# A change to a kernel

A Trainium2 kernel in raw Bass. Each change is traced through the code before it is run; then its result is given, and at the end why.

## The inputs

The reference program's inputs, by name, type and shape:

~~~text
L0_attn_x: float32 [1, 2048, 128]
L0_attn_Wq: float32 [128, 128]
L0_attn_bq: float32 [128]
L0_attn_Wk: float32 [128, 128]
L0_attn_bk: float32 [128]
L0_attn_Wv: float32 [128, 128]
L0_attn_bv: float32 [128]
L0_attn_q_conv: float32 [128, 4]
L0_attn_k_conv: float32 [128, 4]
L0_attn_v_conv: float32 [128, 4]
L0_attn_Wa: float32 [128, 16]
L0_attn_ba: float32 [16]
L0_attn_Wb: float32 [128, 16]
L0_attn_bb: float32 [16]
L0_attn_Wg: float32 [128, 128]
L0_attn_bg: float32 [128]
L0_attn_gn_scale: float32 [128]
L0_attn_gn_bias: float32 [128]
L0_attn_Wo: float32 [128, 128]
L0_attn_bo: float32 [128]
L0_ffn_Wr1: float32 [128, 64]
L0_ffn_br1: float32 [64]
L0_ffn_ln_scale: float32 [64]
L0_ffn_ln_bias: float32 [64]
L0_ffn_Wr2: float32 [64, 8]
L0_ffn_br2: float32 [8]
L0_ffn_W1: float32 [8, 128, 1024]
L0_ffn_b1: float32 [8, 1024]
L0_ffn_W2: float32 [8, 512, 128]
L0_ffn_b2: float32 [8, 128]
L1_attn_ln1_scale: float32 [128]
L1_attn_ln1_bias: float32 [128]
L1_attn_Wq: float32 [128, 16, 8]
L1_attn_bq: float32 [16, 8]
L1_attn_Wk: float32 [128, 16, 8]
L1_attn_bk: float32 [16, 8]
L1_attn_Wv: float32 [128, 16, 8]
L1_attn_bv: float32 [16, 8]
L1_attn_Wo: float32 [16, 8, 128]
L1_attn_bo: float32 [128]
L1_attn_ln2_scale: float32 [128]
L1_attn_ln2_bias: float32 [128]
L1_attn_W1: float32 [128, 512]
L1_attn_b1: float32 [512]
L1_attn_W2: float32 [512, 128]
L1_attn_b2: float32 [128]
L1_ffn_Win: float32 [128, 64]
L1_ffn_bin_: float32 [64]
L1_ffn_W1: float32 [64, 16]
L1_ffn_b1: float32 [64, 16]
L1_ffn_W2: float32 [64, 16]
L1_ffn_b2: float32 [64]
L1_ffn_Wout: float32 [64, 128]
L1_ffn_bout: float32 [128]
L2_attn_wq: float32 [128, 128]
L2_attn_wk: float32 [128, 128]
L2_attn_wv: float32 [128, 128]
L2_attn_wgq: float32 [128, 64]
L2_attn_wgk: float32 [128, 64]
L2_attn_wgv: float32 [128, 64]
L2_attn_r_out_w: float32 [64, 128]
L2_attn_gate_local_w: float32 [16, 8]
L2_attn_gate_remote_w: float32 [16, 8]
L2_attn_w_out: float32 [128, 128]
L2_ffn_W_r: float32 [128, 128]
L2_ffn_W_k: float32 [128, 128]
L2_ffn_W_v: float32 [128, 128]
L2_ffn_mu_r: float32 [128]
L2_ffn_mu_k: float32 [128]
L3_attn_Wq: float32 [128, 1024]
L3_attn_Wkv: float32 [128, 2048]
L3_attn_Wo: float32 [1024, 128]
L3_attn_bo: float32 [128]
L3_ffn_attn_nw: float32 [128]
L3_ffn_attn_nb: float32 [128]
L3_ffn_wg: float32 [128, 8]
L3_ffn_inter_w: float32 [8, 128, 512]
L3_ffn_inter_b: float32 [8, 512]
L3_ffn_output_w: float32 [8, 512, 128]
L3_ffn_output_b: float32 [8, 128]
L3_ffn_res_inter_w: float32 [128, 512]
L3_ffn_res_inter_b: float32 [512]
L3_ffn_res_output_w: float32 [512, 128]
L3_ffn_res_output_b: float32 [128]
L3_ffn_res_coef: float32 [128, 2]
~~~

## The kernel

This version passes the check below. Parts that the changes do not touch are left out, as marked.

~~~python
import math
from contextlib import ExitStack, contextmanager
import concourse.bass as bass
from concourse import mybir
F32 = mybir.dt.float32
ALU = mybir.AluOpType
ACT = mybir.ActivationFunctionType
AX = mybir.AxisListType
ds = bass.ds
P = 128
TOK = 2048
CH = 512
NCH = TOK // CH
NT = TOK // P
HEADS, HD = 16, 8
# ... lines 16 to 19 left out
def sbuf(nc, name, shape):
    return nc.sbuf_tensor(f"{name}_{nc.next_id()}", shape, F32)
def psum(nc, name, shape):
    return nc.psum_tensor(f"{name}_{nc.next_id()}", shape, F32)
def cs(c):
    return slice(c * CH, (c + 1) * CH)
@contextmanager
def stage(nc, *signals):
    sems = [nc.alloc_semaphore(f"{name}_{nc.next_id()}") for name in signals]
    with nc.Block() as block:
        yield (block, *sems)
    nc.clear_and_free_semaphores(sems)
    nc.all_engine_barrier()
# ... lines 33 to 45 left out
    at, n = {}, 0
# ... lines 47 to 49 left out
        at[name] = n
        n += rows
    return at, -(-n // P)
def constants(nc, m, inp, alloc, x_dram):
    at, tiles = row_of_vectors()
    m.at = at
    m.ident = alloc("ident", [P, P])
# ... lines 57 to 65 left out
    m.col = lambda name, i=0, n=P: m.cols[0:n, at[name] + i:at[name] + i + 1]
    with ExitStack() as own:
        rows = own.enter_context(sbuf(nc, "vector_rows", [P, tiles, P]))
        turned = own.enter_context(psum(nc, "vectors_turned", [P, tiles, CH]))
        with stage(nc, "rows_zeroed", "ones_set", "shaped", "rows_loaded", "vectors_turned", "cols_ready",
# ... lines 71 to 102 left out
            def load(eng, names):
                for name in names:
                    tile, r = divmod(at[name], P)
                    src = inp[name]
                    if len(src.shape) == 2:
                        src = src.rearrange("a b -> (a b)")
# ... lines 109 to 112 left out
            def _(sp):
                sp.dma_start(m.xn[:].rearrange("p (n f) -> p n f", f=P), x_dram.rearrange("b (n p) f -> p (b n) f", p=P)).then_inc(x_loaded, 16)
                sp.wait_ge(rows_zeroed, 1)
                load(sp, list(VECTORS)[0::2])
                sp.wait_ge(x_loaded, 16)
            @block.scalar
            def _(act):
                act.wait_ge(rows_zeroed, 1)
                load(act, list(VECTORS)[1::2])
# ... lines 122 to 133 left out
            def _(pe):
                pe.wait_ge(shaped, 6)
                pe.wait_ge(rows_loaded, 16 * len(VECTORS))
                for t in range(tiles):
                    pe.transpose(turned[:, t, 0:P], rows[:, t, :], m.ident[:]).then_inc(vectors_turned, 1)
def turn_in(nc, m):
    with ExitStack() as own:
        ps = own.enter_context(psum(nc, "x_turned", [P, NCH, CH]))
        with stage(nc, "x_turned", "xT_ready") as (block, x_turned, xT_ready):
            @block.tensor
            def _(pe):
                for n in range(NT):
                    c, k = divmod(n, CH // P)
                    pe.transpose(ps[:, c, k * P:(k + 1) * P], m.xn[:, n * P:(n + 1) * P], m.ident[:]).then_inc(x_turned, 1)
            @block.vector
            def _(dve):
                for c in range(NCH):
                    dve.wait_ge(x_turned, (c + 1) * (CH // P))
                    dve.tensor_copy(m.x[:, cs(c)], ps[:, c, :]).then_inc(xT_ready, 1)
# ... lines 153 to 155 left out
        ps = own.enter_context(psum(nc, "y_turned", [P, NCH, CH]))
        with stage(nc, "y_turned", "y_copied", "y_stored") as (block, y_turned, y_copied, y_stored):
            @block.tensor
            def _(pe):
                for n in range(NT):
                    c, k = divmod(n, CH // P)
                    pe.transpose(ps[:, c, k * P:(k + 1) * P], m.x[:, n * P:(n + 1) * P], m.ident[:]).then_inc(y_turned, 1)
            @block.vector
            def _(dve):
                dve.wait_ge(r.gathered, 16 * NT)
                for n in range(NT):
                    c, k = divmod(n, CH // P)
                    dve.wait_ge(y_turned, (c + 1) * (CH // P))
                    dve.scalar_tensor_tensor(out=xtm[:, n, :], in0=r.moe[:, n, :], scalar=r.weight[:, n:n + 1],
                                             in1=ps[:, c, k * P:(k + 1) * P], op0=ALU.mult, op1=ALU.add).then_inc(y_copied, 1)
            @block.sync
            def _(sp):
                out = out_dram.rearrange("b (n p) f -> p (b n) f", p=P)
                for c in range(NCH):
                    sp.wait_ge(y_copied, 4 * c + 4)
                    sp.dma_start(out[:, 4 * c:4 * c + 4, :], xtm[:, 4 * c:4 * c + 4, :]).then_inc(y_stored, 16)
                sp.wait_ge(y_stored, 16 * NCH)
def layernorm(nc, m, src, dst, eps, width=P, scale=None, bias=None, after=None, loads=()):
# ... lines 179 to 190 left out
            def _(sp):
                for tile, source in loads:
                    sp.dma_start(tile, source).then_inc(loaded, 16)
                if loads:
                    sp.wait_ge(loaded, 16 * len(loads))
            @block.tensor
            def _(pe):
                for c in range(NCH):
                    pe.matmul(mean[w, c, :], m.mean_w[w, w], src[w, cs(c)], start=True, stop=True).then_inc(mean_ready, 1)
                for c in range(NCH):
                    pe.wait_ge(squared, c + 1)
                    pe.matmul(var[w, c, :], m.mean_w[w, w], work[w, cs(c)], start=True, stop=True).then_inc(var_ready, 1)
# ... lines 203 to 233 left out
def load_all(nc, loads):
    with stage(nc, "loaded") as (block, loaded):
        @block.sync
        def _(sp):
            for dst, src in loads[0::2]:
                sp.dma_start(dst, src).then_inc(loaded, 16)
            sp.wait_ge(loaded, 16 * len(loads))
        @block.scalar
        def _(act):
            for dst, src in loads[1::2]:
                act.dma_start(dst, src).then_inc(loaded, 16)
# ... lines 245 to 247 left out
SEG = 32
NSEG = TOK // SEG
PAIRS = SEG // 2
# ... lines 251 to 299 left out
            def _(sp):
                sp.wait_ge(zero_set, 1)
                sp.dma_start(r.slots.rearrange("(n p) f -> p n f", p=P), zero[:].unsqueeze(1).to_broadcast([P, 2 * TILES, ROW]))\
                  .then_inc(r.zeroed, 16)
                sp.wait_ge(r.zeroed, 16)
# ... lines 305 to 447 left out
        ps = own.enter_context(psum(nc, "proj", [P, 2, 4, CH]))
# ... lines 449 to 461 left out
            def _(pool):
                pool.wait_ge(r.zeroed, 16)
                for i in range(2 * NT):
                    k, n = divmod(i, NT)
                    pool.indirect_dma_start(out=r.slots, out_offset=bass.IndirectOffsetOnAxis(ap=r.slot[:, i:i + 1], axis=0),
                                            in_=r.rows[:, k, n, :], in_offset=None, bounds_check=TILES * TILE - 1,
                                            oob_is_err=False).then_inc(r.scattered, 16)
# ... lines 469 to 583 left out
JG = 8
NJG = NSEG // JG
LAG = 14
# ... lines 587 to 589 left out
def l0_recur(nc, m, r, w1, w2):
    with ExitStack() as own:
# ... lines 592 to 608 left out
        tps = own.enter_context(psum(nc, "slots_turned", [P, CH]))
# ... lines 610 to 613 left out
        with stage(nc, "z_set", "qa_ready", "bd_ready", "us_ready", "os_ready", "zs_ready", "zks_ready", "az_ready",
# ... lines 615 to 626 left out
            heads = m.head_ones[:].rearrange("p (h e) -> p h e", e=HD).unsqueeze(1).to_broadcast([P, JG, HEADS, HD])
# ... lines 628 to 942 left out
def l0_output(nc, m, inp, r):
    with ExitStack() as own:
        sb = lambda name, shape: own.enter_context(sbuf(nc, name, shape))
        wo = sb("w_o", [P, P])
# ... lines 947 to 949 left out
        ps = own.enter_context(psum(nc, "group_sums", [P, CH]))
# ... lines 951 to 954 left out
            def _(act):
                act.activation(sq[:], r.o[:], ACT.Square, accum_out=st[:, 1:2]).then_inc(summed, 1)
                act.wait_ge(chain, 5)
                act.activation(st[:, 4:5], st[:, 4:5], ACT.Sqrt).then_inc(std_ready, 1)
# ... lines 959 to 1005 left out
            def _(pe):
                for c in range(NCH):
                    pe.matmul(ps[:, c, :], wr1[:], m.xn[:, cs(c)], start=True, stop=True).then_inc(up, 1)
            @block.scalar
            def _(act):
                for c in range(NCH):
                    act.wait_ge(up, c + 1)
                    act.activation(h[:, cs(c)], ps[:, c, :], ACT.Identity, bias=m.col("L0_ffn_br1", 0, R)).then_inc(biased, 1)
# ... lines 1014 to 1020 left out
        r.gate, r.wo, r.Z = sb("r_gate", [P, TOK]), sb("r_wo", [P, 2, TOK]), sb("r_Z", [P, 2, HD, NSEG])
# ... lines 1022 to 1043 left out
def layer3_moe(nc, m, inp, r):
    with ExitStack() as own:
# ... lines 1046 to 1048 left out
        disp = nc.dram_tensor(f"dispatched_{nc.next_id()}", [SLOTS, P], F32, kind="Internal").ap()
# ... lines 1050 to 1086 left out
            def _(sp):
                sp.dma_start(w1x[:], inp["L3_ffn_inter_w"].rearrange("e p f -> p e f")).then_inc(loaded, 16)
                sp.wait_ge(const_set, 1)
                sp.dma_start(disp.rearrange("(n p) f -> p n f", p=P), r.moe[:]).then_inc(zeroed, 16)
                sp.dma_start(w2x[:], inp["L3_ffn_output_w"].rearrange("e (t p) n -> p e t n", p=P)).then_inc(loaded, 16)
                sp.dma_start(b2x[:], inp["L3_ffn_output_b"].partition_broadcast(P)).then_inc(loaded, 16)
# ... lines 1093 to 1222 left out
def moe_experts(nc, m, r, disp, w1, w2, b2, loaded, scattered):
    with ExitStack() as own:
# ... lines 1225 to 1229 left out
        tps = own.enter_context(psum(nc, "slots_turned", [P, 2, CH]))
        ups = own.enter_context(psum(nc, "expert_up", [P, 2, FT, CAP]))
        dps = own.enter_context(psum(nc, "expert_down", [P, 2, CH]))
        with stage(nc, "rows0", "rows1", "rows2", "rows3", "turned", "features", "up", "hidden", "down", "biased") as (
# ... lines 1234 to 1236 left out
            def _(sp):
                sp.wait_ge(scattered, 16 * NT)
                src = disp.rearrange("(n p) f -> p n f", p=P)
# ... lines 1240 to 1279 left out
            def _(act):
                for e in range(EXPERTS):
                    if e >= 2:
                        act.wait_ge(down, e - 1)
                    for f in range(FT):
                        act.wait_ge(up, e * FT + f // 2 * 2 + 2)
                        act.activation(hid[:, e % 2, f, :], ups[:, e % 2, f, :], ACT.Gelu_apprx_tanh,
                                       bias=m.col("L3_ffn_inter_b", e * FT + f)).then_inc(hidden, 1)
# ... lines 1288 to 1354 left out
            def _(pool):
                for c in range(NCH):
                    pool.tensor_tensor(m.x[:, cs(c)], m.x[:, cs(c)], base[:, cs(c)], ALU.add).then_inc(based, 1)
# ... lines 1358 to 1383 left out
def layer1_attention(nc, m, inp):
    KEPS = 1e-3
    with ExitStack() as own:
        sb = lambda name, shape: own.enter_context(sbuf(nc, name, shape))
        y, q, xres = sb("l1_y", [P, TOK]), sb("phi_q", [P, TOK]), sb("x_res", [P, TOK])
        wq, wkv, wo, bkv = sb("w_q", [P, P]), sb("w_kv", [P, 2 * P]), sb("w_o", [P, P]), sb("b_kv", [1, 2 * P])
# ... lines 1390 to 1430 left out
                def _(act):
                    for c in range(NCH):
                        act.wait_ge(q_logits, c + 1)
                        act.activation(q[:, cs(c)], qps[:, c, :], ACT.Relu, bias=m.col("L1_attn_bq")).then_inc(q_biased, 1)
# ... lines 1435 to 1456 left out
        with ExitStack() as inner:
            num = inner.enter_context(psum(nc, "numerator", [P, 2, CH]))
            den = inner.enter_context(psum(nc, "denominator", [P, 2, CH]))
            ops = inner.enter_context(psum(nc, "attn_proj", [P, 2, CH]))
            with stage(nc, "num_ready", "den_ready", "logged", "inverted", "attn_ready", "projected", "res_ready", "res_biased") as (
                    block, num_ready, den_ready, logged, inverted, attn_ready, projected, res_ready, res_biased):
                @block.tensor
                def _(pe):
                    def project(c):
                        pe.wait_ge(attn_ready, c + 1)
                        if c >= 2:
                            pe.wait_ge(res_ready, c - 1)
                        pe.matmul(ops[:, c % 2, :], wo[:], q[:, cs(c)], start=True, stop=True).then_inc(projected, 1)
# ... lines 1470 to 1478 left out
                def _(act):
                    act.preload_act_table_set(LN_EXP)
                    for c in range(NCH):
                        act.wait_ge(den_ready, c + 1)
                        act.activation(inv[:, c, :], den[:, c % 2, :], ACT.Ln).then_inc(logged, 1)
                        act.wait_ge(logged, c + 1)
                        act.activation(inv[:, c, :], inv[:, c, :], ACT.Exp, scale=-1.0).then_inc(inverted, 1)
# ... lines 1486 to 1501 left out
        w.inp, w.out = sb("w_in", [P, 2, 2, w.U]), sb("w_out", [P, 2, P])
# ... lines 1503 to 1524 left out
        ps = own.enter_context(psum(nc, "rk", [P, 4, CH]))
# ... lines 1526 to 1549 left out
            def _(act):
                for c in range(NCH):
                    act.wait_ge(r_logits, c + 1)
                    act.activation(rr[:, cs(c)], ps[:, c % 2, :], ACT.Sigmoid).then_inc(r_ready, 1)
                    act.wait_ge(k_logits, c + 1)
                    act.activation(kk[:, cs(c)], ps[:, 2 + c % 2, :], ACT.Relu).then_inc(k_relu, 1)
                    act.wait_ge(k_relu, c + 1)
                    act.activation(kk[:, cs(c)], kk[:, cs(c)], ACT.Square).then_inc(k_ready, 1)
            @block.gpsimd
            def _(pool):
                pool.memset(prev[:, 0:1], 0.0).then_inc(zeroed, 1)
                pool.tensor_copy(prev[:, 1:TOK], m.xn[:, 0:TOK - 1]).then_inc(prev_ready, 1)
                for c in range(NCH):
                    pool.wait_ge(gated, c + 1)
                    pool.tensor_tensor(m.x[:, cs(c)], m.x[:, cs(c)], rr[:, cs(c)], ALU.add).then_inc(added, 1)
# ... lines 1565 to 1586 left out
def l2_window(nc, m, inp, r):
# ... lines 1588 to 1590 left out
    with ExitStack() as own:
# ... lines 1592 to 1596 left out
        wv = sb("w_v", [P, P])
# ... lines 1598 to 1606 left out
        tps = own.enter_context(psum(nc, "window_turned", [P, 2, CH]))
        ops = own.enter_context(psum(nc, "window_out", [P, 2, CH]))
# ... lines 1609 to 1792 left out
def l2_latent(nc, m, inp, r):
# ... lines 1794 to 1796 left out
    with ExitStack() as own:
# ... lines 1798 to 1813 left out
        tps = own.enter_context(psum(nc, "latent_turned", [P, 2, CH]))
        rps = own.enter_context(psum(nc, "latent_out", [P, 2, CH]))
        with stage(nc, "mask_set", "pooled", "kv_raw", "blocks", "q_raw", "q_ready", "scored", "shifted", "maxed",
# ... lines 1817 to 1849 left out
            def _(pe):
# ... lines 1851 to 1855 left out
                def project(n):
                    if not before(n, 1):
                        pe.wait_ge(q_ready, n)
                    pe.matmul(qps[:, 0:P], wg[:, 0:2, :].rearrange("p a n -> p (a n)"), tile(m.xn, n), start=True, stop=True).then_inc(q_raw, 1)
# ... lines 1860 to 1889 left out
            def _(act):
# ... lines 1891 to 1895 left out
                def exp(n, k):
                    act.wait_ge(less_max, n + 1)
                    act.activation(x[:, k], x[:, k], ACT.Exp).then_inc(exped, 1)
                def body(n, k):
# ... lines 1900 to 1904 left out
                    act.wait_ge(turned, n + 1)
                    if not before(n, 2):
                        act.wait_ge(out_raw, n - 1)
                    act.activation(pt[:, par].rearrange("p a n -> p (a n)"), tps[:, par, :], ACT.Copy).then_inc(pt_ready, 1)
# ... lines 1909 to 1914 left out
            def _(dve):
# ... lines 1916 to 1936 left out
                def front(n, k):
                    par = k % 2
                    if not before(n, 4):
                        dve.wait_ge(turned, n - 3)
# ... lines 1941 to 1947 left out
                def middle(n, k):
                    dve.wait_ge(exped, n + 1)
# ... lines 1950 to 1968 left out
def layer2_attention(nc, m, inp):
    with ExitStack() as own:
# ... lines 1971 to 1978 left out
        with ExitStack() as inner:
            r.k = inner.enter_context(sbuf(nc, "l2_k", [P, TOK]))
            with psum(nc, "qk_proj", [P, 2, NCH, CH]) as ps, stage(nc, "q_raw", "k_raw", "q_ready", "k_ready", "gates") as (
                    block, q_raw, k_raw, q_ready, k_ready, gates):
                @block.tensor
                def _(pe):
                    for c in range(NCH):
                        pe.matmul(ps[:, 0, c, :], w[:, 0, :], m.xn[:, cs(c)], start=True, stop=True).then_inc(q_raw, 1)
                        pe.matmul(ps[:, 1, c, :], w[:, 1, :], m.xn[:, cs(c)], start=True, stop=True).then_inc(k_raw, 1)
                @block.scalar
                def _(act):
                    for c in range(NCH):
                        act.wait_ge(q_raw, c + 1)
                        act.activation(r.q[:, cs(c)], ps[:, 0, c, :], ACT.Copy).then_inc(q_ready, 1)
                @block.vector
                def _(dve):
                    for i, name in enumerate(("L2_attn_gate_local_w", "L2_attn_gate_remote_w")):
                        dve.tensor_scalar(gate_w[:, i, :], m.head_ones[:], m.col(name), None, ALU.mult).then_inc(gates, 1)
                    for c in range(NCH):
                        dve.wait_ge(k_raw, c + 1)
                        dve.tensor_copy(r.k[:, cs(c)], ps[:, 1, c, :]).then_inc(k_ready, 1)
# ... lines 2000 to 2004 left out
        ops = own.enter_context(psum(nc, "l2_out", [P, 2, CH]))
        with stage(nc, "logits", "gated", "rem_raw", "local_scaled", "rem_scaled", "mixed", "projected", "added") as (
                block, logits, gated, rem_raw, local_scaled, rem_scaled, mixed, projected, added):
            @block.tensor
            def _(pe):
                def project(c):
                    pe.wait_ge(mixed, c + 1)
                    if c >= 2:
                        pe.wait_ge(added, c - 1)
                    pe.matmul(ops[:, c % 2, :], w[:, 2, :], r.local[:, cs(c)], start=True, stop=True).then_inc(projected, 1)
# ... lines 2015 to 2025 left out
            def _(act):
                for c in range(NCH):
                    if c >= 2:
                        act.wait_ge(mixed, c - 1)
                    for i in range(2):
                        act.wait_ge(logits, 2 * c + i + 1)
                        act.activation(gate[:, i, c % 2, :], gps[:, i, c % 2, :], ACT.Sigmoid).then_inc(gated, 1)
            @block.vector
            def _(dve):
                def add(c):
                    dve.wait_ge(projected, c + 1)
                    dve.tensor_tensor(m.x[:, cs(c)], ops[:, c % 2, :], m.x[:, cs(c)], ALU.add).then_inc(added, 1)
# ... lines 2038 to 2058 left out
def layer3_attention(nc, m, inp, r):
    H, DH = 16, 64
    SCALE, EPS = DH ** -0.5, 1e-8
    LIFT = 2.0 ** 14
    VW = 2 * DH + 1
    PAIRS = NT // 2
    LAG = 2
    ORDER = [NT - 1 - p // 2 if p % 2 == 0 else p // 2 for p in range(NT)]
    BLOCKS = NT + 1
# ... lines 2068 to 2071 left out
    UBANK, OBANK = 6, 7
# ... lines 2073 to 2087 left out
    NEXP = exps_before(NT)
# ... lines 2089 to 2096 left out
    def heads(eng, prologue, head, epilogue):
        prologue(lambda per_head, k, ahead=0: per_head * (ahead - 1) + k)
        def pair(i, first, last):
            for par in range(2):
                head(lambda per_head, k, ahead=0: i * (2 * per_head) + (par + ahead) * per_head + k,
                     par, i, first and par == 0, last and par == 1)
        for i in range(H // 2):
            pair(i, i == 0, i == H // 2 - 1)
        epilogue(lambda per_head, k, ahead=0: H * per_head + ahead * per_head + k)
    def heads_in_line(prologue, head, epilogue):
        prologue(lambda per_head, k, ahead=0: per_head * (ahead - 1) + k)
        for h in range(H):
            head(lambda per_head, k, ahead=0: (h + ahead) * per_head + k, h % 2, h, h == 0, h == H - 1)
        epilogue(lambda per_head, k, ahead=0: H * per_head + ahead * per_head + k)
    def shift(at, par, p, n=NT):
        d = p // n
        return (lambda per_head, k, ahead=0: at(per_head, k, ahead + d)), (par if d == 0 else 1 - par), p % n
# ... lines 2114 to 2119 stand in the diff
            v_all = o_all[:].bitcast(F16)
            qs2, kh2, kl2 = (sb(n, [P, 2, TOK], F16) for n in ("q_pair", "k_high", "k_low"))
            v2 = sb("v_pair", [P, 2, NT, VW + 1], F16)
            p32 = sb("p", [P, 2, BLOCKS, P])
            ph, pl = sb("p_high", [P, 2, BLOCKS, P], F16), sb("p_low", [P, 2, BLOCKS, P], F16)
            pTh, pTl = sb("pT_high", [P, 2, BLOCKS, P], F16), sb("pT_low", [P, 2, BLOCKS, P], F16)
            tri = sb("past", [P, P])
            mx, bias = sb("half_max", [P, 2, 2]), sb("exp_bias", [P, NT])
            raw = sb("o_raw", [P, 2, NT, VW])
# ... lines 2129 to 2142 stand in the diff
                def turned_before(eng, turned, at, p):
                    for before in held_by(p):
                        now, _, b = shift(at, 0, before)
                        wait(eng, turned[b % 4], now(16 * PER_SLOT, turns_by(b)))
                @block.sync
                def _(sp):
                    def load(h):
                        for dst, src in ((wq, inp["L3_attn_Wq"]), (wk, inp["L3_attn_Wkv"])):
                            for r in range(2):
                                sp.dma_start(dst[:, h % 2, r, :], src[:, ds(h * DH, DH)]).then_inc((w_loaded0, w_loaded1)[h % 2], 16)
                    def turn_high(at, p):
                        buf, b0, n = place(p)
                        wait(sp, p_high, at(NT, p + 1))
                        wait(sp, summed, at(PAIRS, p // 2 + 1 - 2))
                        sp.dma_start_transpose(pTh[:, buf, b0:b0 + n, :], flat(ph[:, buf, b0:b0 + n, :]))\
                          .then_inc(high_turned[p % 4], 16)
                    def turn_low(at, p):
                        buf, b0, n = place(p)
                        wait(sp, p_low, at(NT, p + 1))
                        sp.dma_start_transpose(pTl[:, buf, b0:b0 + n, :], flat(pl[:, buf, b0:b0 + n, :]))\
                          .then_inc(low_turned[p % 4], 16)
                    def prologue(at):
                        sp.dma_start(wv[:], inp["L3_attn_Wkv"][:, ds(H * DH, H * DH)]).then_inc(wv_loaded, 16)
                        load(0)
                        load(1)
                    def head(at, par, h, first, last):
                        for p in range(NT):
                            if not first or p >= 1:
                                turn_low(*shift(at, par, p - 1)[::2])
                            turn_high(at, p)
# ... lines 2173 to 2178 stand in the diff
                @block.gpsimd
                def _(pool):
                    def finish(at, par, pair, piece):
                        n = slice(piece * NT // 2, (piece + 1) * NT // 2)
                        if piece == 0:
                            wait(pool, o_out, at(PAIRS, PAIRS))
                        part = lambda a: raw[:, par, n, a:a + DH]
                        pool.tensor_tensor(part(0), part(0), part(DH), ALU.add).then_inc(o_summed, 1)
                        wait(pool, o_summed, at(2, piece + 1))
                        wait(pool, den_inverted, at(1, 1))
                        pool.tensor_tensor(o_all[:, ds(pair, 1), n, par, :], part(0).unsqueeze(1),
                                           den[:, par, 1, n].unsqueeze(1).unsqueeze(3).to_broadcast([P, 1, NT // 2, DH]), ALU.mult)\
                            .then_inc(o_ready, 1)
                    def mask(at, p):
                        buf, b0, n = place(p)
                        wait(pool, exped, at(NEXP, exps_before(p + 1)))
                        diag = p32[:, buf, b0 + n - 1, :]
                        pool.tensor_tensor(diag, diag, tri[:], ALU.mult).then_inc(masked, 1)
                    def low(at, p):
# ... lines 2198 to 2200 left out
                        pool.tensor_tensor(flat(pl[:, buf, b0:b0 + n, :]), flat(p32[:, buf, b0:b0 + n, :]),
                                           flat(ph[:, buf, b0:b0 + n, :]), ALU.subtract).then_inc(p_low, 1)
                    def prologue(at):
# ... lines 2204 to 2209 left out
                        pool.memset(v2[:, :, :, 2 * DH:VW + 1], 1.0).then_inc(const_set, 1)
# ... lines 2211 to 2214 left out
                    def head(at, par, i, first, last):
                        for p in range(NT):
                            mask(at, p)
                            if not first or p >= 1:
                                low(*shift(at, par, p - 1)[::2])
                            if not first and p in (8, 10):
                                before, before_par, _ = shift(at, par, -1)
                                finish(before, before_par, i if par else i - 1, (p - 8) // 2)
                    def epilogue(at):
# ... lines 2224 to 2228 left out
                def _(pe):
                    def free(at, p, half, first):
# ... lines 2231 to 2241 left out
                        wait(pe, half_maxed, now(2 * NT, 2 * p + 2 - half, ahead))
                        if half in exps_of(p):
                            wait(pe, exped, now(NEXP, exps_by(p, half), ahead))
                    def unit_free(at, u):
                        kind = UNITS[u - 1][0]
                        wait(pe, q_low if kind == "q" else k_lows, at(NCH, unit_count((u - 1) % PAIRS), 1 if u else 0))
                    def project(at, par, u, b):
                        kind, c = UNITS[u]
                        if u == 0:
                            wait(pe, (w_loaded0, w_loaded1)[par], at(32, 64 - 32 * par, 1))
                        w, done = (wq, q_raw) if kind == "q" else (wk, k_raw)
                        pe.matmul(ps[:, b, :], w[:, par, :, :].rearrange("p r d -> p (r d)"), m.xn[:, cs(c)],
                                  start=True, stop=True).then_inc(done, 1)
                    def values(n, g, b):
                        pe.matmul(ps[:, b, :], m.xn[:, n * P:(n + 1) * P], wv[:, g * CH:(g + 1) * CH],
                                  start=True, stop=True).then_inc(v_raw, 1)
                    def scores(at, par, p, half):
                        b = banks(p, half)
                        now, par, p = shift(at, par, p)
                        if p == 0 and half == 1:
                            wait(pe, k_lows, now(NCH, NCH))
                            wait(pe, q_low, now(NCH, 2))
                        if p == NT // 2 and half == 1:
                            wait(pe, q_low, now(NCH, NCH))
# ... lines 2266 to 2270 left out
                    def products(pair):
                        return [(p, part, b) for p in (2 * pair, 2 * pair + 1) for part in range(2) for b in range(ORDER[p] + 1)]
                    def add_up(at, par, pair, piece, pieces):
                        work = products(pair)
                        mine = work[piece * len(work) // pieces:(piece + 1) * len(work) // pieces]
                        for p, part, b in mine:
# ... lines 2277 to 2279 left out
                            if (p, part, b) == work[0]:
                                wait(pe, o_out, at(PAIRS, pair))
                                if pair == 0:
                                    wait(pe, const_set, 3)
                                    wait(pe, v_copied, at(4, 4))
                            mm = pe.matmul(o_pair[:, p % 2, 0:VW], (pTh, pTl)[part][:, buf, b0 + b, :], v2[:, par, b, 0:VW],
# ... lines 2286 to 2294 stand in the diff
                                        scores(at, par, 2 * s + 2 + i, half)
                                    if (i, half) == (0, 0) and not last:
                                        unit_free(at, s)
                                        project(at, 1 - par, s, UBANK)
                                    if (i, half) != (0, 1) and (not first or s >= LAG):
                                        now, v_par, pair = shift(at, par, s - LAG, PAIRS)
                                        add_up(now, v_par, pair, 2 * i + 1 - half - 1, 3)
                    def prologue(at):
# ... lines 2303 to 2307 left out
                        for u in range(len(UNITS)):
                            pe.wait_ge(v_low, 2 * NT - 7 + u)
                            project(at, 0, u, u % 8)
                        pe.wait_ge(q_low, NCH)
                        for p in range(2):
                            for half in (1, 0):
                                if (p, half) == (1, 0):
                                    free(shift(at, 0, NT)[0], p, half, False)
                                scores(at, 1, NT + p, half)
                    def epilogue(at):
# ... lines 2318 to 2324 stand in the diff
                        kind, c = UNITS[u]
                        if kind == "q":
                            wait(act, q_raw, at(NCH, unit_count(u), 1))
                            act.activation(qs2[:, par, cs(c)], ps[:, b, :], ACT.Copy, scale=SCALE).then_inc(q_high, 1)
                        else:
                            wait(act, k_raw, at(NCH, unit_count(u), 1))
                            act.activation(kh2[:, par, cs(c)], ps[:, b, :], ACT.Copy).then_inc(k_highs, 1)
                    def values_high(n, g, b):
                        act.wait_ge(v_raw, 2 * n + g + 1)
                        act.activation(v_all[:, 4 * g:4 * g + 4, n, :, 0:DH], ps[:, b, :].rearrange("p (h r d) -> p h r d", r=2, d=DH),
                                       ACT.Copy).then_inc(v_high, 1)
                    def exp(at, p):
                        buf, b0, n = place(p)
                        wait(act, biased, at(NT, p + 1))
                        wait(act, p_low, at(NT, held_by(p)[-1] + 1))
                        for half in exps_of(p):
                            first, w = 8 * half, min(n - 8 * half, 8)
                            act.activation(flat(p32[:, buf, b0 + first:b0 + first + w, :]),
                                           flat(ps[:, banks(p, half), :])[:, 0:w * P], ACT.Exp,
                                           bias=bias[:, p:p + 1]).then_inc(exped, 1)
                    def copy_v(par, pair, piece):
                        n = slice(piece * NT // 4, (piece + 1) * NT // 4)
                        act.activation(v2[:, par, n, 0:2 * DH], v_all[:, pair, n, par, :] if isinstance(pair, int) else
                                       o_all[:, ds(pair, 1), n, par, :].bitcast(F16).rearrange("p o n d -> p (o n) d"), ACT.Copy)\
                           .then_inc(v_copied, 1)
                    def split(at, p):
# ... lines 2351 to 2353 left out
                        act.activation(flat(ph[:, buf, b0:b0 + n, :]), flat(p32[:, buf, b0:b0 + n, :]), ACT.Copy)\
                           .then_inc(p_high, 1)
                    def out(at, par, pair):
                        wait(act, summed, at(PAIRS, pair + 1))
# ... lines 2358 to 2370 stand in the diff
                                if i:
                                    exp(at, 2 * s + 1)
                                if not first or s + i:
# ... lines 2374 to 2379 stand in the diff
                        for u in range(len(UNITS)):
                            high(at, 0, u, u % 8)
                        act.wait_ge(v_low, 2 * NT)
                        act.wait_ge(const_set, 2)
                        for piece in range(4):
                            copy_v(0, 0, piece)
                    def epilogue(at):
# ... lines 2387 to 2393 stand in the diff
                        kind, c = UNITS[u]
                        if kind == "q":
                            wait(dve, q_high, at(NCH, unit_count(u), 1))
                            low_part = qs2[hi, par, cs(c)]
                            dve.scalar_tensor_tensor(out=low_part, in0=ps[hi, b, :], scalar=SCALE, in1=low_part,
                                                     op0=ALU.mult, op1=ALU.subtract).then_inc(q_low, 1)
                        else:
                            wait(dve, k_highs, at(NCH, unit_count(u), 1))
                            dve.tensor_tensor(kl2[:, par, cs(c)], ps[:, b, :], kh2[:, par, cs(c)], ALU.subtract)\
                               .then_inc(k_lows, 1)
                    def values_low(n, g, b):
                        dve.wait_ge(v_high, 2 * n + g + 1)
                        dve.tensor_tensor(v_all[:, 4 * g:4 * g + 4, n, :, DH:2 * DH], ps[:, b, :].rearrange("p (h r d) -> p h r d", r=2, d=DH),
                                          v_all[:, 4 * g:4 * g + 4, n, :, 0:DH], ALU.subtract).then_inc(v_low, 1)
                    def maxima(at, p):
                        b = [banks(p, half) for half in range(2)]
                        now, _, p = shift(at, 0, p)
                        for half in (1, 0):
                            wait(dve, scored, now(2 * NT, 2 * p + 2 - half))
                            dve.tensor_reduce(mx[:, p % 2, half:half + 1], flat(ps[:, b[half], :]), AX.X, ALU.max, negate=True)\
                               .then_inc(half_maxed, 1)
                        wait(dve, half_maxed, now(2 * NT, 2 * p + 2))
                        wait(dve, exped, now(NEXP, exps_before(p + 1), -1))
                        dve.tensor_scalar(bias[:, p:p + 1], mx[:, p % 2, 0:1], mx[:, p % 2, 1:2], math.log(LIFT),
                                          ALU.min, ALU.add).then_inc(biased, 1)
                    def denominators(at, par):
                        wait(dve, o_out, at(PAIRS, PAIRS))
                        dve.tensor_scalar(den[:, par, 0, :], raw[:, par, :, 2 * DH], EPS * LIFT, None, ALU.add)\
                           .then_inc(den_set, 1)
                        wait(dve, den_set, at(1, 1))
                        dve.reciprocal(den[:, par, 1, :], den[:, par, 0, :]).then_inc(den_inverted, 1)
                    def head(at, par, i, first, last):
                        for s in range(PAIRS):
                            for i in range(2):
                                if not (last and s == PAIRS - 1):
                                    maxima(at, 2 * s + 2 + i)
                                if i and not last:
                                    low(at, 1 - par, s, UBANK)
                            if s == 3 and not first:
                                denominators(*shift(at, par, -1)[:2])
                    def prologue(at):
                        for u in range(2 * NT):
                            values_low(u // 2, u % 2, u % 8)
                        for u in range(len(UNITS)):
                            low(at, 0, u, u % 8)
                        for p in range(2):
# ... lines 2440 to 2482 stand in the diff
        alloc = lambda name, shape: own.enter_context(sbuf(nc, name, shape))
        m.x = alloc("x_features", [P, TOK])
        m.xn = alloc("xn_features", [P, TOK])
        constants(nc, m, inp, alloc, inp["L0_attn_x"])
# ... lines 2487 to 2517 left out
~~~

## The check

Each version is built for the chip and then run in the instruction-level simulator with its race detector on. The run must end, and the outputs must be finite and agree with the reference within bounds. A version can fail by a data race, a semaphore race, a deadlock, NaN or inf, wrong values, a read of memory that it has not written, or a refusal by the build. The simulator fills memory that was never written with NaN and refuses most reads of bytes that still belong to an earlier tile. The race detector takes semaphore waits and drains, with what follows from them, as order. Queue order serves between TensorE's matmuls and transposes, except in the row-tile case below; on another engine it does not order a compute instruction's write after an earlier compute instruction's read, whatever the distance. It also counts as data races, when nothing orders them, two engines on one PSUM bank and 32-partition quadrant, reads included; two matmuls from different row tiles of one tiling mode into one bank and quadrant; and two Pool instructions in which different Q7 cores both read or both write the same 16 partitions, the cores being counted from each operand's start partition. A wait on an engine's compute instruction covers its earlier compute instructions. Most reads of SBUF or PSUM bytes last written under another tensor's name are refused, padding included.

## Change 1, to the kernel above

~~~diff
--- before.py
+++ after.py
@@ -2114,6 +2114,7 @@
     with ExitStack() as own:
         sb = lambda name, shape, dt=F32: own.enter_context(nc.sbuf_tensor(f"{name}_{nc.next_id()}", shape, dt))
         o_all = sb("o_all", [P, H // 2, NT, 2, DH])
+        KT = H * DH // P
         with ExitStack() as inner:
             sb = lambda name, shape, dt=F32: inner.enter_context(nc.sbuf_tensor(f"{name}_{nc.next_id()}", shape, dt))
             wq, wk, wv = sb("w_q2", [P, 2, 2, DH]), sb("w_k2", [P, 2, 2, DH]), sb("w_v", [P, H * DH])
@@ -2129,14 +2130,26 @@
             den = sb("den", [P, 2, 2, NT])
             ps = inner.enter_context(psum(nc, "scores", [P, 8, CH]))
             flat = lambda x: x.rearrange("p b c -> p (b c)")
+            wo = wv[:].rearrange("p (k n) -> p k n", k=KT)
+            GROUPS, IN_LAST_HEAD, TURNED_AHEAD = KT * NCH, PAIRS, PAIRS + 2
+            turn_bank = lambda g: UBANK if g < IN_LAST_HEAD else NCH + g % 4
+            def chunk_places(c):
+                places = sorted(ORDER.index(n) for n in range(4 * c, 4 * c + 4))
+                assert places == list(range(places[0], places[0] + 8, 2))
+                return slice(places[0], places[0] + 7, 2), [ORDER[p] for p in places]
+            def o_chunk(g):
+                return o_all[:, g // NCH, chunk_places(g % NCH)[0], :, :].rearrange("p n r d -> p n (r d)")
+            by_tile = lambda x: x.rearrange("p (n q) -> p n q", n=4)
             o_pair = ps[:, OBANK, :].rearrange("p (r c) -> p r c", r=2)
             with stage(nc, "wv_loaded", "w_loaded0", "w_loaded1", "const_set", "q_raw", "k_raw", "v_raw", "q_high", "q_low", "k_highs",
                        "k_lows", "v_high", "v_low", "v_copied", "scored", "half_maxed", "biased", "exped", "masked",
                        "p_high", "p_low", "hT0", "hT1", "hT2", "hT3", "lT0", "lT1", "lT2", "lT3",
-                       "summed", "o_out", "den_set", "den_inverted", "o_summed", "o_ready") as (
+                       "summed", "o_out", "den_set", "den_inverted", "o_summed", "o_ready", "o_turned", "o_T_copied",
+                       "wo_loaded", "projected", "added") as (
                     block, wv_loaded, w_loaded0, w_loaded1, const_set, q_raw, k_raw, v_raw, q_high, q_low, k_highs, k_lows, v_high, v_low,
                     v_copied, scored, half_maxed, biased, exped, masked, p_high, p_low,
-                    hT0, hT1, hT2, hT3, lT0, lT1, lT2, lT3, summed, o_out, den_set, den_inverted, o_summed, o_ready):
+                    hT0, hT1, hT2, hT3, lT0, lT1, lT2, lT3, summed, o_out, den_set, den_inverted, o_summed, o_ready,
+                    o_turned, o_T_copied, wo_loaded, projected, added):
                 high_turned, low_turned = (hT0, hT1, hT2, hT3), (lT0, lT1, lT2, lT3)
                 turns_by = lambda p: 16 * (p // 4 + 1)
                 PER_SLOT = NT // 4
@@ -2173,6 +2186,9 @@
                             if p == 5 and not last and h + 2 < H:
                                 wait(sp, q_raw, at(NCH, NCH))
                                 load(h + 2)
+                            if p == 5 and first:
+                                sp.wait_ge(v_raw, 2 * NT)
+                                sp.dma_start(wo, inp["L3_attn_Wo"].rearrange("(k p) n -> p k n", p=P)).then_inc(wo_loaded, 16)
                     def epilogue(at):
                         turn_low(*shift(at, 0, -1)[::2])
                     heads_in_line(prologue, head, epilogue)
@@ -2286,9 +2302,27 @@
                                            start=(part == 0 and b == 0), stop=(part == 1 and b == n - 1))
                         if piece == pieces - 1:
                             mm.then_inc(summed, 1)
-                    def head(at, par, i, first, last):
+                    def turn_o(g):
+                        pe.wait_ge(o_ready, 4 * (g // NCH + 1))
+                        if g == 0:
+                            pe.wait_ge(q_low, H * NCH)
+                            pe.wait_ge(k_lows, H * NCH)
+                        reused = g - (1 if g < IN_LAST_HEAD else 4)
+                        if reused >= 0:
+                            pe.wait_ge(o_T_copied, reused + 1)
+                        src = o_chunk(g)
+                        for n in range(4):
+                            mm = pe.transpose(ps[:, turn_bank(g), n * P:(n + 1) * P], src[:, n, :], m.ident[:])
+                        mm.then_inc(o_turned, 1)
+                    def project_o(g):
+                        k, c = divmod(g, NCH)
+                        pe.wait_ge(o_T_copied, g + 1)
+                        pe.matmul(by_tile(ps[:, c, :]), wo[:, k, :], o_chunk(g), start=(k == 0), stop=(k == KT - 1)).then_inc(projected, 1)
+                    def head(at, par, h, first, last):
                         for s in range(PAIRS):
                             for i in range(2):
+                                if last and i == 1:
+                                    turn_o(s)
                                 for half in (1, 0):
                                     if not (last and s == PAIRS - 1):
                                         free(at, 2 * s + 2 + i, half, first)
@@ -2318,7 +2352,17 @@
                         for pair in range(-LAG, 0):
                             now, v_par, k = shift(at, 0, pair, PAIRS)
                             add_up(now, v_par, k, 0, 1)
-                    heads(pe, prologue, head, epilogue)
+                        pe.wait_ge(wo_loaded, 16)
+                        pe.wait_ge(exped, H * NEXP)
+                        pe.wait_ge(half_maxed, H * 2 * NT)
+                        for g in range(IN_LAST_HEAD, TURNED_AHEAD):
+                            turn_o(g)
+                        pe.wait_ge(o_out, H * PAIRS)
+                        for g in range(GROUPS):
+                            project_o(g)
+                            if g + TURNED_AHEAD < GROUPS:
+                                turn_o(g + TURNED_AHEAD)
+                    heads_in_line(prologue, head, epilogue)
                 @block.scalar
                 def _(act):
                     def high(at, par, u, b):
@@ -2358,13 +2402,16 @@
                         if pair == 0:
                             wait(act, o_ready, at(2, -2))
                         act.activation(raw[:, par, 2 * pair:2 * pair + 2, :], o_pair[:, :, 0:VW], ACT.Copy).then_inc(o_out, 1)
+                    def copy_o(g):
+                        act.wait_ge(o_turned, g + 1)
+                        act.activation(o_chunk(g), by_tile(ps[:, turn_bank(g), :]), ACT.Copy).then_inc(o_T_copied, 1)
                     def head(at, par, h, first, last):
                         for s in range(PAIRS):
                             exp(at, 2 * s)
                             if LAG < s <= LAG + 4 and not last:
                                 if s == LAG + 1:
                                     wait(act, summed, at(PAIRS, 0))
-                                copy_v(1 - par, h + par, s - LAG - 1)
+                                copy_v(1 - par, (h + 1) // 2, s - LAG - 1)
                             if not first or s > LAG:
                                 out(*shift(at, par, s - LAG - 1, PAIRS))
                             for i in range(2):
@@ -2374,6 +2421,8 @@
                                     split(*shift(at, par, 2 * s + i - 1)[::2])
                                 if i and not last:
                                     high(at, 1 - par, s, UBANK)
+                                if i and last:
+                                    copy_o(s)
                     def prologue(at):
                         for u in range(2 * NT):
                             values_high(u // 2, u % 2, u % 8)
@@ -2387,7 +2436,9 @@
                         split(*shift(at, 0, -1)[::2])
                         for pair in range(-LAG - 1, 0):
                             out(*shift(at, 0, pair, PAIRS))
-                    heads(act, prologue, head, epilogue)
+                        for g in range(IN_LAST_HEAD, GROUPS):
+                            copy_o(g)
+                    heads_in_line(prologue, head, epilogue)
                 @block.vector
                 def _(dve):
                     def low(at, par, u, b):
@@ -2440,43 +2491,16 @@
                             maxima(at, NT + p)
                     def epilogue(at):
                         denominators(shift(at, 0, -1)[0], 1)
+                        for c in range(NCH):
+                            dve.wait_ge(projected, GROUPS - NCH + c + 1)
+                            tiles = chunk_places(c)[1]
+                            whole = tiles == sorted(tiles)
+                            for i, n in enumerate((4 * c,) if whole else tiles):
+                                w = CH if whole else P
+                                here = slice(n * P, n * P + w)
+                                dve.scalar_tensor_tensor(out=m.x[:, here], in0=ps[:, c, i * P:i * P + w], scalar=m.col("L3_attn_bo"),
+                                                         in1=m.x[:, here], op0=ALU.add, op1=ALU.add).then_inc(added, 1)
                     heads(dve, prologue, head, epilogue)
-        wo = own.enter_context(sbuf(nc, "w_o3", [P, H * DH // P, P]))
-        oT = own.enter_context(sbuf(nc, "o_T", [P, 2, CH]))
-        tps = own.enter_context(psum(nc, "o_turned", [P, 2, CH]))
-        ops = own.enter_context(psum(nc, "o_proj", [P, NCH, CH]))
-        KT = H * DH // P
-        load_all(nc, [(wo[:], inp["L3_attn_Wo"].rearrange("(k p) n -> p k n", p=P))])
-        with stage(nc, "turned", "copied", "projected", "added") as (block, turned, copied, projected, added):
-            @block.tensor
-            def _(pe):
-                def project(i):
-                    c, k = divmod(i, KT)
-                    pe.wait_ge(copied, i + 1)
-                    pe.matmul(ops[:, c, :], wo[:, k, :], oT[:, i % 2, :], start=(k == 0), stop=(k == KT - 1)).then_inc(projected, 1)
-                for i in range(NCH * KT):
-                    c, k = divmod(i, KT)
-                    if i >= 2:
-                        pe.wait_ge(copied, i - 1)
-                    for n in range(4):
-                        mm = pe.transpose(tps[:, i % 2, n * P:(n + 1) * P], o_all[:, k, ORDER.index(4 * c + n), :, :].rearrange("p r d -> p (r d)"), m.ident[:])
-                    mm.then_inc(turned, 1)
-                    if i:
-                        project(i - 1)
-                project(NCH * KT - 1)
-            @block.scalar
-            def _(act):
-                for i in range(NCH * KT):
-                    act.wait_ge(turned, i + 1)
-                    if i >= 2:
-                        act.wait_ge(projected, i - 1)
-                    act.activation(oT[:, i % 2, :], tps[:, i % 2, :], ACT.Copy).then_inc(copied, 1)
-            @block.vector
-            def _(dve):
-                for c in range(NCH):
-                    dve.wait_ge(projected, (c + 1) * KT)
-                    dve.scalar_tensor_tensor(out=m.x[:, cs(c)], in0=ops[:, c, :], scalar=m.col("L3_attn_bo"),
-                                             in1=m.x[:, cs(c)], op0=ALU.add, op1=ALU.add).then_inc(added, 1)
 def build(nc, inp, out):
     with ExitStack() as own:
         m = Named()
~~~

### Trace

1. The hunks in order.
 - KT = 1024/128 = 8 is defined earlier.
 - `wo` becomes a view of `wv` ([P, 1024] as [P, 8, 128]). GROUPS = 32, IN_LAST_HEAD = 8, TURNED_AHEAD = 10. `turn_bank` is bank 6 for g < 8, else 4 + g % 4. `chunk_places`, `o_chunk`, `by_tile` and five semaphores are added.
 - SP loads `wo` in head 0 at p == 5.
 - PE gains `turn_o`, `project_o`, turns in the last head and an epilogue of projections, and moves to `heads_in_line`.
 - ACT gains `copy_o`, `copy_v` takes pair `(h + 1) // 2`, and it moves to `heads_in_line`.
 - DVE adds bias and residual in its epilogue.
 - The old stage with `wo`, `oT`, `tps`, `ops` goes.

2. Shapes of `chunk_places`. ORDER for p even is 15 - p/2, for p odd p//2: 15,0,14,1,13,2,12,3,11,4,10,5,9,6,8,7. c = 0: tiles 0..3 at places 1,3,5,7, slice(1, 8, 2), tiles [0,1,2,3]. c = 1: tiles 4..7 at 9,11,13,15, slice(9, 16, 2), four places. c = 2: tiles 8..11 at 14,12,10,8, sorted 8,10,12,14, tiles [11,10,9,8]. c = 3: places 0,2,4,6, tiles [15,14,13,12]. The assert holds. `o_chunk` gives [P, 4, 128], since "r d" is contiguous, with a tile step of 256. Legal.

3. Does the old layout match? The old code used `ORDER.index(4 * c + n)` as the place, and k as the head pair. The new g gives k = g // 4 and c = g % 4, with columns in place order. The DVE epilogue puts column block i at tile `tiles[i]` for c = 2 and 3, and the whole 512 for c = 0 and 1. The tile-to-column mapping agrees.

4. Transposed data goes back into `o_chunk(g)`. The source [token, feature] of tile n becomes [feature, token] in the same 128 columns. PE reads for the transpose precede `o_turned`, on which `copy_o` waits with g + 1. `mm.then_inc` sits on the fourth transpose; a wait on it covers the earlier ones. The matmul's moving operand is [128, 4, 128] = 512 columns into one bank through `by_tile`, fp32 throughout. `wo[:, k, :]` is [128, 128].

5. When is `o_all` ready? `o_ready` counts two per head, so 4 per pair. `turn_o(g)` waits for 4 * (g // 4 + 1): g = 0..3 needs 4, g = 4..7 needs 8, met after heads 0..3. In the last head, 15, this is long past. For g = 8, 9 the wait is 12. For g = 28 it is 32, the total. Pool's `finish` for head 15 is in its epilogue, whose lines 2224 to 2228 are left out; the old stage needed that result too. It waits on `o_out` and `den_inverted`, and DVE `denominators` waits on `o_out`, before DVE's new waits on `projected`. No cycle there.

6. Does another reader of `o_all` remain? `v_all` is a bitcast of `o_all`: V for pair j sits in `o_all[:, j]`. `copy_v` in head h copies V for head h + 1, pair (h + 1)//2. The old call with i = h//2 and par gave i + par: h = 1 gives 1, and (1 + 1)//2 = 1; h = 2 gives 1 + 0, and 3//2 = 1; h = 14 gives 7, and 15//2 = 7. These agree. `copy_v` handles the int. Pairs 0 and 1 are V-free by head 15, since `finish` already overwrote them. ACT writes of `o_chunk` follow Pool's writes through `o_ready` to PE to `o_turned`.

7. Are the ahead lambdas equal? `heads` has i * 2 * per_head + (par + ahead) * per_head + k = (h + ahead) * per_head + k. `heads_in_line` gives the same with par = h % 2. PE's `head` does not use h; the inner loop reuses i only as the slot. ACT's inner `for i` likewise. Pool and DVE keep `heads` with the same integers.

8. `wo` over `wv`. Readers of `wv` are the `values` matmuls, 2 * NT = 32 increments of `v_raw`. SP waits for 32 before the DMA, so write after read is ordered. The element count is 8 * 128 = 1024, equal to H * DH. The tensor name is the same. PE waits `wo_loaded` 16 before `project_o`. Is SP's wait a deadlock? `v_raw` comes from PE's prologue and needs nothing from SP head 0 at p = 5. The same `if` position is inside the p loop and runs once.

9. Bank 6, UBANK, in the last head. Before, `project` used it in heads 0..14 for units s = 0..7, with readers ACT `high` and DVE `low`. At g = 0 PE waits `q_low` and `k_lows` at H * NCH = 64. Units total 8 per head, NCH of each kind, over 16 heads: 64 each. The last units are projected in head 14 (for head 15), and `low` there comes from head 14, so the counts are complete. DVE `low` waits on `q_high` and `k_highs`, so ACT's reads are covered. Do scores use bank 6? `banks(p, half)` is not printed, but UBANK is used in heads 0..14 beside scores with only unit waits, and OBANK is 7. `free` concerns banks 0..5 by that reading. `reused` = g - 1 waits `o_T_copied` g, so bank 6 is single-buffered and ordered.

10. PE and ACT progress in the last head. PE at slot (s, i = 1) calls `turn_o(s)`, waiting for `copy_o(s - 1)`, done by ACT at the end of slot s - 1. ACT gets there after `exp(2(s-1)+1)` and `split`.
 - s = 1: `copy_o(0)` follows exp(1), out if any, split; exp(1) needs scores 0, 1, issued at slot s = -1 ahead, i.e. the previous head's final slots. PE at (1, 0) has issued scores 4.
 - ACT's `out` at s - 1 waits `summed` for pair s - 1 - LAG - 1 = s - 4, while PE has added pair s - 3 (shifted) by the end of slot s - 1. Met.
 - PE's scores at slot s wait by `free` on exps of earlier pieces, and ACT's exp order is held by `copy_o(s)` only until `turn_o(s)` is done; PE issues `turn_o(s)` before scores(2s + 3).
 - ACT after `copy_o(s)` runs exp(2s + 2), whose scores PE issued at (s, 0). PE's `turn_o(s)` needs only `copy_o(s - 1)`. `copy_o(s)` needs only `turn_o(s)`. No cycle: PE at (s, 0) needs exps around 2s + 2 minus two places, i.e. at most about 2s, which ACT runs after `copy_o(s - 1)`, already fed by `turn_o(s - 1)`. Could `free` at (s, 0) need exp(2s + 1)? That too precedes `copy_o(s)` in ACT's order, so it stays feasible.

11. Epilogue turns. After `exped` = H * NEXP and `half_maxed` = 512 all score banks 0..5 are read out. g = 8 gives bank 4, g = 9 bank 5. Reuse waits `reused` = g - 4: for g = 8, `o_T_copied` 5; g = 9, 6. Banks: g = 10 → 6, and bank 6 was last used by g = 7. `turn_o(10)` waits `o_T_copied` ≥ 7, that is g = 6. Is g = 7's copy ordered? `turn_o(10)` is issued after `project_o(0)`, which waits only 1. Does anything else cover it? Before the projections PE waits `o_out` at H * PAIRS = 128, whose last increment is ACT's `out` in the epilogue. ACT queue has `copy_o(7)` at the end of head 15, before those outs; a wait on an engine's compute instruction covers its earlier compute instructions. Closed.

12. Bank 7 for g = 11: o_pair's last reader is that same last `out`, ordered by the 128 wait. g = 12 reuses bank 4 of g = 8 with wait 9; g = 13 waits 10. g = 31 goes to bank 7 after g = 27, wait 28. Banks 4 to 7 never meet projection banks 0 to 3.

13. Does the `o_out` wait block ACT? ACT's epilogue runs split and outs, then `copy_o(8)`. PE's turns 8, 9 precede the wait, needing `o_T_copied` 5, 6. Outs wait `summed`, from PE's earlier add_ups. Fine. Loop: `project_o(g)` needs copy g, and turn g was issued at projection g - 10. `turn_o(28)` comes after project_o(18) and needs `o_ready` 32, from Pool, which needs `o_out` and DVE. No cycle.

14. Accumulation: four groups open, in banks 0 to 3, one each, start at k = 0, g = 0..3. The Trainium skill's PSUM page says the first matmul clears the whole bank × quadrant bits; each bank holds one group. The start in banks 0..3 follows the `exped` and `half_maxed` waits. DVE waits `projected` 28 + c + 1, the stop matmul g = 28 + c. `m.x` residual writes by DVE touch disjoint columns; `added` is waited by nobody, and the stage end orders the rest.

15. WAR on `o_chunk`: ACT copies for g in place, PE reads the same region only. Pool's `finish` write for pair 7 precedes by `o_ready`. Raw increments per semaphore come from one engine each: `o_turned` PE, `o_T_copied` ACT, `wo_loaded` one DMA. Semaphores grow 33 to 38, small against the 256 on the core, of which some are reserved. SBUF use falls after the inner stage and `wo` adds none. ACT Copy and Exp share a set, Copy as filler, so the tables hold.

16. Forecast. Every new wait count closes. The riskiest access is `turn_o(10)` into bank 6, where its own wait leaves g = 7's copy uncovered; `pe.wait_ge(o_out, H * PAIRS)` closes it. The remaining doubt is the unprinted `banks`, `free` and Pool epilogue. A pass is expected.

Verdict before the run: it passes the check (chance of passing: 82 in 100).

### Result

The version passed the check. It also gave the right result on a Trainium2 chip.

## Why change 1 passed

A near version failed with a data race:

~~~text
PsumBankConflict: PSUM bank conflict (core 0): Activation READ(scores_9973) and the earlier PE WRITE(scores_9973) both use PSUM bank 7, partitions 0-31, and nothing orders them: the earlier instruction is PE instruction #3254 and engine Activation is only synchronized with PE instructions through #3253.
Prior Instruction I-14455 :  PE Matmult wait:S[o_ready_10008]>=4 out=[dt.float32@scores_9973_set+3968:[[4096, 128], [1, 128]]] in=[dt.float32@ident_51_set:[[128, 128], [1, 128]], dt.float32@o_all_9955_set:[[16384, 128], [1, 128]]] start_tensor_calc=True stop_tensor_calc=True is_transpose=True tile_size=(128, 128) tile_position=(0, 0)  update:S[o_turned_10009]++1
[cut]
~~~

From that version to this one (the hunks that bear on the fault; 2 others are left out):

~~~diff
--- before.py
+++ after.py
@@ -2132,20 +2132,23 @@
             flat = lambda x: x.rearrange("p b c -> p (b c)")
             wo = wv[:].rearrange("p (k n) -> p k n", k=KT)
-            oT = flat(p32[:, 0, 0:NT, :]).rearrange("p (c n) -> p c n", c=NCH)
+            GROUPS, IN_LAST_HEAD, TURNED_AHEAD = KT * NCH, PAIRS, PAIRS + 2
+            turn_bank = lambda g: UBANK if g < IN_LAST_HEAD else NCH + g % 4
             def chunk_places(c):
                 places = sorted(ORDER.index(n) for n in range(4 * c, 4 * c + 4))
                 assert places == list(range(places[0], places[0] + 8, 2))
                 return slice(places[0], places[0] + 7, 2), [ORDER[p] for p in places]
-            o_pair = ps[:, OBANK, 0:2 * VW].rearrange("p (r c) -> p r c", r=2)
-            o_turn = ps[:, OBANK, CH - P:CH]
+            def o_chunk(g):
+                return o_all[:, g // NCH, chunk_places(g % NCH)[0], :, :].rearrange("p n r d -> p n (r d)")
+            by_tile = lambda x: x.rearrange("p (n q) -> p n q", n=4)
+            o_pair = ps[:, OBANK, :].rearrange("p (r c) -> p r c", r=2)
             with stage(nc, "wv_loaded", "w_loaded0", "w_loaded1", "const_set", "q_raw", "k_raw", "v_raw", "q_high", "q_low", "k_highs",
                        "k_lows", "v_high", "v_low", "v_copied", "scored", "half_maxed", "biased", "exped", "masked",
                        "p_high", "p_low", "hT0", "hT1", "hT2", "hT3", "lT0", "lT1", "lT2", "lT3",
                        "summed", "o_out", "den_set", "den_inverted", "o_summed", "o_ready", "o_turned", "o_T_copied",
-                       "wo_loaded", "last_turned", "last_copied", "projected", "added") as (
+                       "wo_loaded", "projected", "added") as (
                     block, wv_loaded, w_loaded0, w_loaded1, const_set, q_raw, k_raw, v_raw, q_high, q_low, k_highs, k_lows, v_high, v_low,
                     v_copied, scored, half_maxed, biased, exped, masked, p_high, p_low,
                     hT0, hT1, hT2, hT3, lT0, lT1, lT2, lT3, summed, o_out, den_set, den_inverted, o_summed, o_ready,
-                    o_turned, o_T_copied, wo_loaded, last_turned, last_copied, projected, added):
+                    o_turned, o_T_copied, wo_loaded, projected, added):
                 high_turned, low_turned = (hT0, hT1, hT2, hT3), (lT0, lT1, lT2, lT3)
                 turns_by = lambda p: 16 * (p // 4 + 1)
@@ -2300,16 +2303,25 @@
                         if piece == pieces - 1:
                             mm.then_inc(summed, 1)
-                    def turn_o(pair, n):
-                        k = pair * NT + n
-                        if n == 0:
-                            pe.wait_ge(o_ready, 4 * (pair + 1))
-                        if k:
-                            pe.wait_ge(o_T_copied, k)
-                        pe.transpose(o_turn, o_all[:, pair, n, :, :].rearrange("p r d -> p (r d)"), m.ident[:]).then_inc(o_turned, 1)
+                    def turn_o(g):
+                        pe.wait_ge(o_ready, 4 * (g // NCH + 1))
+                        if g == 0:
+                            pe.wait_ge(q_low, H * NCH)
+                            pe.wait_ge(k_lows, H * NCH)
+                        reused = g - (1 if g < IN_LAST_HEAD else 4)
+                        if reused >= 0:
+                            pe.wait_ge(o_T_copied, reused + 1)
+                        src = o_chunk(g)
+                        for n in range(4):
+                            mm = pe.transpose(ps[:, turn_bank(g), n * P:(n + 1) * P], src[:, n, :], m.ident[:])
+                        mm.then_inc(o_turned, 1)
+                    def project_o(g):
+                        k, c = divmod(g, NCH)
+                        pe.wait_ge(o_T_copied, g + 1)
+                        pe.matmul(by_tile(ps[:, c, :]), wo[:, k, :], o_chunk(g), start=(k == 0), stop=(k == KT - 1)).then_inc(projected, 1)
                     def head(at, par, h, first, last):
                         for s in range(PAIRS):
                             for i in range(2):
-                                if par == 1 and h >= 2:
-                                    turn_o(h // 2 - 1, 2 * s + i)
+                                if last and i == 1:
+                                    turn_o(s)
                                 for half in (1, 0):
                                     if not (last and s == PAIRS - 1):
@@ -2344,20 +2356,11 @@
                         pe.wait_ge(exped, H * NEXP)
                         pe.wait_ge(half_maxed, H * 2 * NT)
-                        pe.wait_ge(o_T_copied, (H // 2 - 1) * NT)
-                        for c in range(NCH):
-                            for k in range(KT - 1):
-                                pe.matmul(ps[:, c, :].rearrange("p (n q) -> p n q", n=4), wo[:, k, :],
-                                          o_all[:, k, chunk_places(c)[0], :, :].rearrange("p n r d -> p n (r d)"), start=(k == 0), stop=False)
-                        pe.wait_ge(o_ready, 2 * H)
-                        pe.wait_ge(q_low, H * NCH)
-                        pe.wait_ge(k_lows, H * NCH)
-                        for c in range(NCH):
-                            for i in range(4):
-                                mm = pe.transpose(ps[:, NCH + c, i * P:(i + 1) * P],
-                                                  o_all[:, KT - 1, chunk_places(c)[0].start + 2 * i, :, :].rearrange("p r d -> p (r d)"), m.ident[:])
-                            mm.then_inc(last_turned, 1)
-                        for c in range(NCH):
-                            pe.wait_ge(last_copied, c + 1)
-                            pe.matmul(ps[:, c, :], wo[:, KT - 1, :], oT[:, c, :], start=False, stop=True).then_inc(projected, 1)
+                        for g in range(IN_LAST_HEAD, TURNED_AHEAD):
+                            turn_o(g)
+                        pe.wait_ge(o_out, H * PAIRS)
+                        for g in range(GROUPS):
+                            project_o(g)
+                            if g + TURNED_AHEAD < GROUPS:
+                                turn_o(g + TURNED_AHEAD)
                     heads_in_line(prologue, head, epilogue)
                 @block.scalar
@@ -2400,8 +2403,7 @@
                             wait(act, o_ready, at(2, -2))
                         act.activation(raw[:, par, 2 * pair:2 * pair + 2, :], o_pair[:, :, 0:VW], ACT.Copy).then_inc(o_out, 1)
-                    def copy_o(pair, n):
-                        k = pair * NT + n
-                        act.wait_ge(o_turned, k + 1)
-                        act.activation(o_all[:, pair, n, :, :].rearrange("p r d -> p (r d)"), o_turn, ACT.Copy).then_inc(o_T_copied, 1)
+                    def copy_o(g):
+                        act.wait_ge(o_turned, g + 1)
+                        act.activation(o_chunk(g), by_tile(ps[:, turn_bank(g), :]), ACT.Copy).then_inc(o_T_copied, 1)
                     def head(at, par, h, first, last):
                         for s in range(PAIRS):
@@ -2418,8 +2420,8 @@
                                 if not first or s + i:
                                     split(*shift(at, par, 2 * s + i - 1)[::2])
-                                if h % 2 == 1 and h >= 2:
-                                    copy_o(h // 2 - 1, 2 * s + i)
                                 if i and not last:
                                     high(at, 1 - par, s, UBANK)
+                                if i and last:
+                                    copy_o(s)
                     def prologue(at):
                         for u in range(2 * NT):
~~~

The tightest places are the PSUM banks that the transposed output borrows while attention still runs. `o_pair` is bank 7: PE sums into it and ACT `out` reads it, ordered for a read only by `summed`.

The near version put `o_turn = ps[:, OBANK, CH - P:CH]` in that bank, offset 3968 = 7 × 512 + 384. Its `turn_o(0, 0)` waited only on `o_ready` ≥ 4, so nothing tied it to the current `out`. ACT was synchronized through PE #3253 and the transpose was #3254. The ACT read is likely `out`; the message does not name it. Disjoint columns do not help: the Trainium skill's PSUM page and the message both go by bank and 32-partition quadrant.

Here turns 0 to 7 go to `UBANK` (6). In the last head `project` is skipped by `not last`, and `turn_o(0)` waits for `q_low` and `k_lows` at 64, so the last unit reads are over. Each later turn there waits for the preceding copy. Bank 7 is first turned into by g = 11, after `pe.wait_ge(o_out, H * PAIRS)`, 128, the last `out`. The same wait covers `copy_o(7)`, earlier in ACT's queue, before g = 10 reuses bank 6; its own wait reaches only `copy_o(6)`. Banks 4 and 5 are freed by the `exped` and `half_maxed` totals.

The trace in hindsight. The forecast was right. Steps 9, 11 and 12 decided it: bank 6 idle in the last head, and the `o_out` wait of 128 ahead of banks 6 and 7 in the epilogue.

Step 15 is false: "Semaphores grow 33 to 38". The stage names 35 before the change and 40 after, with five added; the conclusion about 256 is unaffected.

Step 9 took the score banks as 0..5 from unprinted `banks`, and step 10 guessed what `free` waits for. Step 5 left Pool's epilogue open. The pass settles that these raised no conflict and no deadlock in this build, and the chip run gave the right result.

To carry over. When work is slipped into a PSUM bank that a running pipeline still uses, check that a wait covers the other engine's latest read of that bank, whatever the columns; a wait on the data's readiness need not do this.
